# A change to a kernel

A Trainium2 kernel in raw Bass. Each change is traced through the code before it is run; then its result is given, and at the end why.

## The inputs

From the reference program:

~~~python
kernel_name = 'mk_adaln_ffn_d2_seqx_r4_0a4ad8'
~~~

The reference program's inputs, by name, type and shape:

~~~text
x: float32 [32, 64, 1024]
itok_B_0_15: int32 [32]
itok_B_2_6: int32 [32]
L0_cond_weights: float32 [16, 64, 64]
L0_ffn_W_base: float32 [1024, 1024]
L0_ffn_b_base: float32 [1024]
L0_ffn_enc0: float32 [32, 1024]
L0_ffn_enc1: float32 [8, 1024]
L0_ffn_coefs0: float32 [3, 1024, 32]
L0_ffn_coefs1: float32 [3, 1024, 8]
L0_ffn_mask0: bool [3, 1024, 32]
L0_ffn_mask1: bool [3, 1024, 8]
L1_cond_W_gate: float32 [2752, 1024]
L1_cond_W_up: float32 [2752, 1024]
L1_cond_W_down: float32 [1024, 2752]
L1_cond_A_gate: float32 [1, 16, 16, 1024]
L1_cond_B_gate: float32 [1, 16, 2752, 16]
L1_cond_A_up: float32 [1, 16, 16, 1024]
L1_cond_B_up: float32 [1, 16, 2752, 16]
L1_cond_A_down: float32 [1, 16, 16, 2752]
L1_cond_B_down: float32 [1, 16, 1024, 16]
L1_ffn_weight: float32 [1024, 1024]
L1_ffn_bias: float32 [1024]
~~~

## The kernel

This version passes the check below. Parts that the changes do not touch are left out, as marked.

~~~python
from contextlib import ExitStack
import concourse.bass as bass
from concourse import mybir
F32 = mybir.dt.float32
F32R = mybir.dt.float32r
U8 = mybir.dt.uint8
ALU = mybir.AluOpType
ACT = mybir.ActivationFunctionType
P = 128
H = 1024
KC = H // P
F = 2752
PT = 3
NQ = F // (P * PT)
TILES = NQ * PT
FB = NQ * P * PT
FR = F - FB
G = 512
S = 64
NB = 32
NG = NB * S // G
# ... lines 22 to 24 left out
RL = R0 + R1
# ... lines 26 to 30 left out
SPLIT_X, SPLIT_W, SPLIT_AG, SPLIT_AU, SPLIT_REM, SPLIT_GU, SPLIT_BD = 0, 4, 12, 13, 14, 15, 57
# ... lines 32 to 42 stand in the diff
PART_LOWS = PART_PIECES - 2
assert PIECES % 2 == 0 and PART_PIECES % 2 == 0
def first_of(name):
    return HEAD.index(name) if name in HEAD else len(HEAD) + (PART if name in PART else LAST).index(name)
def lows_before(c):
    return sum(not x.startswith("S") for x in (HEAD + PART)[:max(0, c)])
ACTS = TILES + 1
START = 1
CONSTS = 4
# ... lines 52 to 62 stand in the diff
    with ExitStack() as ctx:
        def sb(name, shape, dtype):
            return ctx.enter_context(nc.sbuf_tensor(name, shape, dtype))
        def sem(name):
            return ctx.enter_context(nc.semaphore(name))
        with ExitStack() as early:
            def early_sb(name, shape, dtype=F32):
                return early.enter_context(nc.sbuf_tensor(name, shape, dtype))[:]
# ... lines 71 to 76 left out
            coef, kept = ([early_sb(f"{name}{i}", [P, NE, KC * r]) for i, r in enumerate((R0, R1))]
# ... lines 78 to 90 stand in the diff
        mix = sb("mix", [P, 2, 3, P], F32R)
        mixed = turned[:].rearrange("p (s k t) -> p s k t", s=2, k=KC)
        signs = turned[:].rearrange("p (m o) -> p m o", m=KC)
        down_w = hidden[:, 0:6144].rearrange("p (s j m h) -> p s j m h", s=2, j=PT, m=KC)
        acts = hidden[:, 6144:9216].rearrange("p (s j t) -> p s j t", s=2, j=PT)
        down_later = hidden[:, 0:7168].rearrange("p (s m t) -> p s m t", s=2, m=KC - 1)
        down_first = lora_b[:].rearrange("p s j t f -> p (s j t f)")[:, 0:1024].rearrange("p (s t) -> p s t", s=2)
        nat = sb("nat", [P, NAT_SLOTS, H], F32)
        nat_a = sb("nat_a", [P, 2, 4, 256], F32)
        nat_b = sb("nat_b", [P, 2, 4, 2, PT * RANK], F32)
# ... lines 101 to 107 stand in the diff
        b_col = sb("b_col", [P, KC], F32)
        bias_col = sb("bias_col", [P, KC], F32)
        out_halves = [out_sb[:], nat_down[:].rearrange("p a b -> p (a b)")[:, 0:G // 32 * P]
                      .rearrange("p (n c) -> p n c", c=P)]
        ps = ctx.enter_context(nc.psum_tensor("ps", [P, 8, 512], F32))
# ... lines 113 to 120 left out
        nat_down_full, nat_b_full = sem("nat_down_full"), sem("nat_b_full")
        nat_a_full = [sem("nat_a_full0"), sem("nat_a_full1")]
        nat_b_rem_full, nat_ad_full, nat_sign_full = sem("nat_b_rem_full"), sem("nat_ad_full"), sem("nat_sign_full")
        pool_passed = sem("pool_passed")
        plain_hi, plain_lo = sem("plain_hi"), sem("plain_lo")
        piece_turned, piece_hi, piece_lo = sem("piece_turned"), sem("piece_hi"), sem("piece_lo")
        mix_hi, mix_lo = sem("mix_hi"), sem("mix_lo")
        mixed_psum, mixed_hi, mixed_lo = sem("mixed_psum"), sem("mixed_hi"), sem("mixed_lo")
        xt_copied = sem("xt_copied")
# ... lines 130 to 135 stand in the diff
        act_hi, act_lo = sem("act_hi"), sem("act_lo")
        down_psum, down_added = sem("down_psum"), sem("down_added")
        down_hi, down_lo = sem("down_hi"), sem("down_lo")
        out_psum, out_read = sem("out_psum"), sem("out_read")
        out_sum, out_turned = sem("out_sum"), sem("out_turned")
        out_stored = [sem("out_stored0"), sem("out_stored1")]
# ... lines 142 to 144 left out
        def piece_number(g, q, c):
            return PIECES * g + PART_PIECES * q + c
        def low_number(g, q, c):
            return LOW_PIECES * g + PART_LOWS * q + lows_before(c)
        @block.sync
        def _(sp):
# ... lines 151 to 195 left out
            def load_down(part):
                for fq in range(4):
                    sp.dma_start(nat_down[32 * fq:32 * fq + 32],
                                 down_rows[bass.ds(part, 1), fq].rearrange("a h b c -> (a h) b c"))\
                      .then_inc(nat_down_full, 16)
# ... lines 201 to 212 left out
            def load_x(g, p, ahead=None):
                n = NAT_X + p
                if p == 3:
                    free_nat(g, 0, n)
                elif ahead is not None:
                    sp.wait_ge(piece_turned, piece_number(ahead, NQ - 1, first_of(("U1", "G2", "U2")[p]) + 2))
                sp.dma_start(nat[:, n % NAT_SLOTS, :], x_rows[bass.ds(4 * g + p, 1)].rearrange("a p c -> (a p) c"))\
                  .then_inc(nat_full[n % NAT_SLOTS], 128)
            def load_weight(g, u):
                n = NAT_W + u
                free_nat(g, 0, n)
                sp.dma_start(nat[:, n % NAT_SLOTS, :], scratch[u]).then_inc(nat_full[n % NAT_SLOTS], 128)
            def store(g):
                for half in range(2):
                    sp.wait_ge(out_turned, START + 8 * g + 4 * half + 4)
# ... lines 228 to 249 stand in the diff
                        load_gate_up(g, q, NAT_GU + k, q, k)
                    for k in range(2):
                        load_gate_up(g, q, NAT_GU + PART_UNITS + k, q + 1, k)
                    sp.wait_ge(piece_turned, piece_number(g, q, first_of("D2") + 2))
# ... lines 254 to 276 left out
            for semaphore in out_stored:
                sp.sem_inc(semaphore, 64 * START)
            for u in range(KC):
                sp.wait_ge(w_stored[u], 16)
# ... lines 281 to 294 stand in the diff
        @block.gpsimd
        def _(pool):
            b_rows = [a[0, :, 0:FB, :].rearrange("a (q fq ff j) r -> q a ff fq (j r)", q=NQ, fq=4, j=PT)
# ... lines 298 to 304 stand in the diff
                pool.wait_ge(semaphore, value)
                pool.sem_inc(pool_passed, 1)
# ... lines 307 to 326 left out
            def load_rest(g):
                for b in range(GB):
                    i = chosen(lora_index, g, b)
                    for t in range(2):
# ... lines 331 to 338 stand in the diff
                    for t in range(2):
                        pool.dma_start(nat_b[32 * (b // 2):32 * (b // 2) + 32, t, :, b % 2, :],
                                       b_rows[t][bass.ds(part, 1), bass.ds(i, 1)].rearrange("q a f b c -> (q a f) b c"))\
# ... lines 342 to 350 left out
            def group(g):
                wait(piece_lo, START + LOW_PIECES * g)
                load_a(g, A_gate, 0)
                load_a(g, A_up, 1)
                load_b(g, 0)
# ... lines 356 to 361 stand in the diff
                    wait_turned(g, q - 1, "nextB", 3)
# ... lines 363 to 373 left out
        HALVES = ((slice(0, P // 2), slice(0, G // 2)), (slice(P // 2, P), slice(G // 2, G)))
        def rest_columns(kind):
            return lora_b_rem[:, kind].rearrange("p t (n f) -> p (t n) f", n=2)[:, 0::3, :]
        def bank_of(c):
            return ps[:, T_BANK + c % 2, :]
# ... lines 379 to 390 left out
        def _(act):
            def copy(dst, src):
                return act.activation(dst, src, ACT.Copy)
            def slot_read(g, q, m):
                if m < 3:
                    act.wait_ge(down_psum, START + DOWNS * g)
                elif m < SPLIT_W + 3:
                    act.wait_ge(mixed_psum, START + 8 * g + 2 * (m - 3) + 2)
                elif m < SPLIT_AG + 3:
                    act.wait_ge(x1_psum, 8 * g + m - 3 - SPLIT_W + 1)
                elif m < SPLIT_REM + 3:
                    act.wait_ge(rank_psum, 2 * g + m - 3 - SPLIT_AG + 1)
                elif m == SPLIT_REM + 3:
                    act.wait_ge(rest_psum, g + 1)
                else:
                    k = m - 3 - SPLIT_GU
                    act.wait_ge(up_psum if k % 2 else gate_psum, (START if k % 2 else 0) + TILES * g + PT * q + k // 2 + 1)
# ... lines 408 to 411 left out
            def piece(g, q, c, dst, src, func=ACT.Copy):
                act.wait_ge(piece_turned, piece_number(g, q, c) + 1)
                act.activation(dst, src, func).then_inc(piece_hi, 1)
# ... lines 415 to 420 left out
            def unit(g, q, name, m):
                c = first_of(name)
                slot_read(g, q, m)
                for half in range(2):
                    piece(g, q, c + half, split[:, m % SPLIT_SLOTS, 0, 512 * half:512 * half + 512], bank_of(c + half))
            def sign_unit(g, q, name, u):
                c = first_of(name)
                for half in range(2):
                    piece(g, q, c + half, sign_target(u, half),
# ... lines 430 to 436 stand in the diff
            def lora_b_tiles(g, q, name, part):
                c = first_of(name)
                act.wait_ge(up_psum, START + TILES * g + PT * part)
# ... lines 440 to 446 left out
            def mixing(g, e):
                p, kh = e // 2, e % 2
                b0, b1 = S1_BANKS[e % 3]
                src = ps[:, b0:b1, :].rearrange("p a (k n t) -> p (a k) n t", k=2, n=2)
                act.wait_ge(mixed_psum, START + 8 * g + e + 1)
                copy(acc[:, 4 * kh:4 * kh + 4, P * p:P * p + P], src[:, :, 1, :]).then_inc(xt_copied, 1)
                copy(mixed[:, 0, 4 * kh:4 * kh + 4, P * p:P * p + P], src[:, :, 0, :]).then_inc(mixed_hi, 1)
            def x1_tile(g, u):
                act.wait_ge(x1_sum, 8 * g + u + 1)
# ... lines 456 to 481 stand in the diff
                act_tile(g, q, 0)
                unit(g, q, "G2", SPLIT_GU + 4)
                down_tile(g, q, 1)
                unit(g, q, "U2", SPLIT_GU + 5)
# ... lines 486 to 495 stand in the diff
                sign_unit(g, q, "Sq", q)
# ... lines 497 to 519 left out
            def first_layer_all(g, making):
# ... lines 521 to 527 left out
                            lora_b_tiles(g, 0, "B", 0)
# ... lines 529 to 532 left out
                doubled(g, 0, c, [rest_columns(kind) for kind in range(2)],
# ... lines 534 to 546 stand in the diff
                act_rest(g)
                sign_unit(g, 0, "S6", 6)
                sign_unit(g, 0, "S7", 7)
                unit(g, 0, "G1", SPLIT_GU + 2)
# ... lines 551 to 561 stand in the diff
                    mixing_all(g + 1, True)
# ... lines 563 to 578 left out
        def _(dve):
            def lo(dst, full, hi):
                return dve.tensor_tensor(dst, full, hi.bitcast(F32), ALU.subtract)
# ... lines 582 to 585 left out
            def turn(g, q, c, dst, src):
                if c < 2:
                    dve.wait_ge(piece_lo, START + LOW_PIECES * g)
                else:
                    dve.wait_ge(piece_hi, piece_number(g, q, c - 1))
                    dve.wait_ge(piece_lo, START + low_number(g, q, c - 1))
                dve.transpose(dst, src).then_inc(piece_turned, 1)
            def piece_low(g, q, c, dst, src, hi):
                dve.wait_ge(piece_hi, piece_number(g, q, c) + 1)
                lo(dst, src, hi).then_inc(piece_lo, 1)
# ... lines 596 to 604 left out
            def unit_lows(g, q, c, m):
                s = m % SPLIT_SLOTS
                for half in range(2):
                    cols = slice(512 * half, 512 * half + 512)
                    piece_low(g, q, c + half, split[:, s, 1, cols], bank_of(c + half), split[:, s, 0, cols])
# ... lines 610 to 614 left out
            def adapter_unit(g, name, fill, m):
                dve.wait_ge(nat_a_full[fill], 128 * ((2, 1)[fill] * g + 1))
# ... lines 617 to 623 stand in the diff
                for half in range(2):
                    if c + half >= 2:
                        dve.wait_ge(piece_hi, piece_number(g, q, c + half - 1))
                        dve.wait_ge(piece_lo, START + low_number(g, q, c + half - 1))
                    for m4 in range(4):
                        for hq in range(4):
# ... lines 630 to 636 stand in the diff
                turn_unit(g, 0, first_of(f"S{6 + i}"), nat[:, n % NAT_SLOTS, :])
            def sign_part(g, q):
                dve.wait_ge(nat_sign_full, 64 * ((NQ - 1) * g + q + 1))
# ... lines 640 to 646 stand in the diff
                         rows[:, 4 * half:4 * half + 4, :, :, j])
                for half in range(2):
# ... lines 649 to 677 stand in the diff
                rows = nat_b[:].rearrange("p t fq s (j r) -> p j (t fq) r s", j=PT)
# ... lines 679 to 703 left out
            def x1_total(g, u):
                dve.wait_ge(x1_psum, 8 * g + u + 1)
                dve.wait_ge(xt_copied, 8 * g + 8)
                dve.scalar_tensor_tensor(out=acc[:, u, :], in0=ps[:, X1_BANKS[u], :], scalar=b_col[:, u:u + 1],
                                         in1=acc[:, u, :], op0=ALU.add, op1=ALU.add).then_inc(x1_sum, 1)
            def x1_low(g, u):
# ... lines 710 to 737 stand in the diff
                dve.wait_ge(gate_read, n + 1)
                dve.wait_ge(act_lo, START + n)
# ... lines 740 to 757 stand in the diff
            def part(g, q, last):
# ... lines 759 to 764 left out
                act_tile(g, q, 1)
# ... lines 766 to 792 stand in the diff
                dve.scalar_tensor_tensor(out=gated[:], in0=ps[:, OUT_BANKS[o], :], scalar=bias_col[:, o:o + 1],
                                         in1=x1[:, 0, o, :].bitcast(F32), op0=ALU.add, op1=ALU.add).then_inc(out_read, 1)
# ... lines 795 to 857 left out
            def first_layer_all(g, making):
                for u in range(KC):
# ... lines 860 to 866 left out
                            lora_b_tiles(g, 0, "B", 0)
# ... lines 868 to 871 left out
                    else:
                        weight_unit(g, 0, "REM", NAT_REM, SPLIT_REM)
                    x1_low(g, u)
# ... lines 875 to 888 stand in the diff
                with dve.Fori(0, NQ - 1) as q:
# ... lines 890 to 893 left out
                if not last:
                    mixing_ahead(g + 1)
# ... lines 896 to 902 stand in the diff
# ... lines 903 to 907 left out
            for s in range(2):
                dve.tensor_copy(mix[:, s, 1, :], act_f[:, 0:P]).then_inc(const_set, 1)
# ... lines 910 to 915 stand in the diff
# ... lines 916 to 921 left out
        def _(pe):
            def product(dst, a, b, first, last):
                pe.matmul(dst, a[0], b[0], start=first, stop=False)
                pe.matmul(dst, a[0], b[1], start=False, stop=False)
                return pe.matmul(dst, a[1], b[0], start=False, stop=last)
            def stationary(m, k):
                return [split[:, m % SPLIT_SLOTS, s, P * k:P * k + P] for s in range(2)]
# ... lines 929 to 975 left out
            def rank(g, n):
                wait_unit(g, 0, ("AG", "AU")[n])
                pe.wait_ge(x1_sum, 8 * g + (6, 7)[n])
                of_x1(ps[:, (2, 0)[n], :], SPLIT_AG + n, True, lambda k: pe.wait_ge(x1_lo, 8 * g + k + 1))\
                    .then_inc(rank_psum, 1)
            def gate_up_rest(g):
# ... lines 982 to 984 left out
                pe.wait_ge(piece_lo, START + low_number(g, 0, first_of("BREM") + 1))
                pe.wait_ge(rank_lo, START + 3 * g + 2)
# ... lines 987 to 1007 stand in the diff
            def gate_up_adapter(g, q, k):
                t, j = k % 2, k // 2
                if k == 0:
                    pe.wait_ge(piece_lo, START + low_number(g, q - 1, first_of("nextB") + 3))
                adapter_product(ps[:, k % 3, :], [lora_b[:, kind, j, t, :] for kind in range(3)], t, True)\
                    .then_inc(up_psum if t else gate_psum, 1)
            def part_gate_up(g, q):
                gate_up_adapter(g, q, 0)
                for k, name in enumerate(("nextU0", "nextG1", "U1", "G2", "U2"), 1):
                    gate_up_weight(g, q, k, name, q if k > 2 else q - 1)
# ... lines 1018 to 1060 stand in the diff
                                   start=(m == 0 and s == 0), stop=(m == KC - 1 and s == 1))
                if m == KC - 1:
                    mm.then_inc(out_psum, 1)
# ... lines 1064 to 1103 left out
            def group(g, last):
                for n in range(2):
# ... lines 1106 to 1112 stand in the diff
                    down_part(g, q, False)
                part_gate_up(g, NQ - 1)
# ... lines 1115 to 1150 left out
    row = np.arange(P)
# ... lines 1152 to 1179 left out
~~~

## The check

Each version is built for the chip and then run in the instruction-level simulator with its race detector on. The run must end, and the outputs must be finite and agree with the reference within bounds. A version can fail by a data race, a semaphore race, a deadlock, NaN or inf, wrong values, a read of memory that it has not written, or a refusal by the build. The simulator fills memory that was never written with NaN and refuses most reads of bytes that still belong to an earlier tile.

## Change 1, to the kernel above

~~~diff
--- before.py
+++ after.py
@@ -32,11 +32,11 @@
 SPLIT_UNITS = 60
 PART_UNITS = 6
 assert NAT_UNITS % NAT_SLOTS == SPLIT_UNITS % SPLIT_SLOTS == PART_UNITS % NAT_SLOTS == 0
-HEAD = (["B"] * 3 + ["AG"] * 2 + ["AU"] * 2 + ["REM"] * 2 + ["BREM"] + ["DREM"] * 2 + ["ADREM"]
+HEAD = (["B"] * 3 + ["AG"] * 2 + ["AU"] * 2 + ["REM"] * 2 + ["BREM"] + ["ADREM"]
         + ["G0"] * 2 + ["U0"] * 2 + ["S6"] * 2 + ["S7"] * 2 + ["G1"] * 2)
 PART = (["U1"] * 2 + ["D0"] * 2 + ["G2"] * 2 + ["D1"] * 2 + ["U2"] * 2 + ["D2"] * 2 + ["AD"] + ["nextG0"] * 2
         + ["Sq"] * 2 + ["nextB"] * 3 + ["nextU0"] * 2 + ["nextG1"] * 2)
-LAST = PART[:13] + ["BD"] * 2
+LAST = PART[:13] + ["BD"] * 2 + ["DREM"] * 2
 PART_PIECES = len(PART)
 PIECES = len(HEAD) + (NQ - 1) * PART_PIECES + len(LAST)
 LOW_PIECES = PIECES - 2 * KC
@@ -52,11 +52,13 @@
 S1_BANKS = ((0, 2), (2, 4), (4, 6))
 OUT_BANKS = (0, 1, 2, 6, 7, 3, 4, 5)
 X1_BANKS = (6, 7, 2, 0, 1, 2, 0, 1)
-DOWN_ORDER = (8, 0, 1, 2, 3, 4, 5, 6, 7)
+STAGE = 2 + KC
+DOWNS = STAGE * NQ
+DOWN_BANKS = (3, 4, 5, 3, 4, 5, 3, 4, 5, 3)
+LAST_BANKS = (3, 4, 5, 0, 1, 2, 3, 4, 5, 3)
+ADDED = STAGE
 BASE_SLOTS = 4
-DOWNS = 9 * (1 + NQ)
 T_BANK = 6
-D_BANK = 3
 def build_layers(nc, x, cond_index, lora_index, cond_w, W_base, b_base, enc0, enc1, coefs, masks, fourier, scratch,
                  W_gate, W_up, W_down, A_gate, B_gate, A_up, B_up, A_down, B_down, sign_w, bias, identity,
                  own_batch, out):
@@ -78,13 +80,17 @@
                           for name in ("coef", "kept"))
             coef_mask = [early_sb(f"coef_mask{i}", [P, NE, KC * r], U8) for i, r in enumerate((R0, R1))]
             enc = early_sb("enc", [RL, H])
+        with ExitStack() as late:
+            late.enter_context(nc.sbuf_tensor("below_out", [P, 2 * KC * G + 7168], F32))
+            out_sb = late.enter_context(nc.sbuf_tensor("out_sb", [P, G // 32, P], F32))
         x1 = sb("x1", [P, 2, KC, G], F32R)
         hidden = sb("hidden", [P, 9216], F32R)
         lora_b = sb("lora_b", [P, 3, PT, 2, P], F32R)
         lora_t = sb("lora_t", [P, 2, 2, G], F32R)
-        lora_ad = sb("lora_ad", [P, 2, PT, P], F32R)
+        lora_ad = sb("lora_ad", [P, PT, 4, 64], F32R)
+        ad_rest = sb("ad_rest", [P, 2, 64], F32R)
+        rest_in = sb("rest_in", [P, 2, G], F32R)
         nat_down = sb("nat_down", [P, 32, 96], F32)
-        out_sb = sb("out_sb", [P, G // 32, P], F32)
         turned = sb("turned", [P, 2 * KC * G], F32R)
         split = sb("split", [P, SPLIT_SLOTS, 2, H], F32R)
         lora_b_rem = sb("lora_b_rem", [P, 3, 2, P], F32R)
@@ -101,7 +107,7 @@
         nat_b_rem = sb("nat_b_rem", [P, 2, 2, 2, RANK], F32)
         nat_ad = sb("nat_ad", [P, 4, 96], F32)
         nat_c = sb("nat_c", [P, 4, P], F32)
-        acc = sb("acc", [P, 9, G], F32)
+        acc = sb("acc", [P, 10, G], F32)
         gated = sb("gated", [P, G], F32)
         act_f = sb("act_f", [P, G], F32)
         own_sb = sb("own_sb", [P, GB], F32)
@@ -130,6 +136,8 @@
         x1_psum, x1_sum, x1_hi, x1_lo = sem("x1_psum"), sem("x1_sum"), sem("x1_hi"), sem("x1_lo")
         rank_psum = sem("rank_psum")
         rank_sum, rank_hi, rank_lo = sem("rank_sum"), sem("rank_hi"), sem("rank_lo")
+        ranks_added, ranks_moved, ranks_whole = sem("ranks_added"), sem("ranks_moved"), sem("ranks_whole")
+        acc_zeroed = sem("acc_zeroed")
         rest_psum, rest_moved = sem("rest_psum"), sem("rest_moved")
         gate_psum, up_psum = sem("gate_psum"), sem("up_psum")
         gate_read, up_read = sem("gate_read"), sem("up_read")
@@ -228,22 +236,24 @@
                     for hq in range(4):
                         sp.dma_start(out_rows[bass.ds(g, 1), hq, half].rearrange("a t n c -> (a t) n c"),
                                      out_halves[half][32 * hq:32 * hq + 32]).then_inc(out_stored[half], 16)
+            def load_down_rest(g):
+                sp.wait_ge(piece_turned, piece_number(g, NQ - 1, first_of("D2") + 2))
+                for quadrant in range(4):
+                    sp.dma_start(nat_down[32 * quadrant:32 * quadrant + 32, :, 0:32], down_rest[quadrant % 2])\
+                      .then_inc(nat_down_full, 16)
             def group(g):
                 free_nat(g, 0, NAT_REM)
                 for t in range(2):
                     for hq in range(4):
                         sp.dma_start(nat_quadrant(hq, NAT_REM)[:, 2 * t:2 * t + 2, :], rest_rows[t][hq])\
                           .then_inc(nat_full[NAT_REM % NAT_SLOTS], 16)
-                sp.wait_ge(out_stored[1], 64 * (START + g))
-                for fq in range(2):
-                    sp.dma_start(nat_down[32 * fq:32 * fq + 32, :, 0:32], down_rest[fq]).then_inc(nat_down_full, 32)
                 for k in range(2):
                     load_gate_up(g, 0, NAT_FIRST[k], 0, k)
+                sp.wait_ge(out_stored[1], 64 * (START + g))
+                load_down(0)
                 for i in range(2):
                     load_sign(g, i)
                 load_gate_up(g, 0, NAT_FIRST[2], 0, 2)
-                sp.wait_ge(piece_turned, piece_number(g, 0, first_of("DREM") + 2))
-                load_down(0)
                 with sp.Fori(0, NQ - 1) as q:
                     load_sign_part(g, q)
                     for k in range(3, 6):
@@ -281,14 +291,17 @@
                 load_weight(0, u)
             with sp.Fori(0, NG - 1) as g:
                 group(g)
-                for p in range(4):
+                for p in range(3):
                     load_x(g + 1, p, g)
+                load_down_rest(g)
+                load_x(g + 1, 3, g)
                 load_weight(g + 1, 0)
                 load_weight(g + 1, 1)
                 store(g)
                 for u in range(2, KC):
                     load_weight(g + 1, u)
             group(NG - 1)
+            load_down_rest(NG - 1)
             store(NG - 1)
             for s in range(2):
                 sp.wait_ge(out_stored[s], 64 * (START + NG))
@@ -298,7 +311,7 @@
                       for a in (B_gate, B_up)]
             b_rest = [a[0, :, FB:F, :].rearrange("a (fq ff) r -> a ff fq r", fq=2) for a in (B_gate, B_up)]
             ad_rows = A_down[0, :, :, 0:FB].rearrange("a r (q fq c) -> q a fq r c", q=NQ, fq=4)
-            ad_rest = A_down[0, :, :, FB:F].rearrange("a r (fq c) -> a fq r c", fq=2)
+            ad_last = A_down[0, :, :, FB:F].rearrange("a r (fq c) -> a fq r c", fq=2)
             def chosen(table, g, b):
                 return pool.value_load(table[:, bass.ds(GB * g + b, 1)], min_val=0, max_val=NAD - 1)
             def wait(semaphore, value):
@@ -331,8 +344,10 @@
                         pool.dma_start(nat_b_rem[32 * (b // 2):32 * (b // 2) + 32, t, :, b % 2, :],
                                        b_rest[t][bass.ds(i, 1)].rearrange("a f b c -> (a f) b c"))\
                             .then_inc(nat_b_rem_full, 16)
-                    pool.dma_start(nat_ad[b % 2:64:2, b // 2, 0:32],
-                                   ad_rest[bass.ds(i, 1)].rearrange("a f r c -> (a f) r c")).then_inc(nat_ad_full, 16)
+                    for half in range(2):
+                        pool.dma_start(nat_ad[64 * half + b % 2:64 * half + 64:2, b // 2, 0:32],
+                                       ad_last[bass.ds(i, 1)].rearrange("a f r c -> (a f) r c"))\
+                            .then_inc(nat_ad_full, 16)
             def load_b(g, part):
                 for b in range(GB):
                     i = chosen(lora_index, g, b)
@@ -356,6 +371,9 @@
                 load_rest(g)
                 wait_turned(g, 0, "AG", 2)
                 load_b_down(g)
+                wait(x1_lo, KC * (g + 1))
+                for half in range(2):
+                    pool.memset(acc[:, 5 * half:5 * half + 5, :], 0.0).then_inc(acc_zeroed, 1)
                 wait_turned(g, 0, "ADREM", 1)
                 load_ad(g, 0)
                 with pool.Fori(0, NQ - 1) as q:
@@ -430,7 +448,7 @@
                           bank_of(c + half).rearrange("p (m o) -> p m o", m=4), ACT.Sign)
             def down_tile(g, q, j):
                 c = first_of(f"D{j}")
-                act.wait_ge(down_psum, START + DOWNS * g + 9 * (q + 1))
+                act.wait_ge(down_psum, START + DOWNS * g + STAGE * q)
                 for half in range(2):
                     piece(g, q, c + half, down_w[:, 0, j, 4 * half:4 * half + 4, :],
                           bank_of(c + half).rearrange("p (m h) -> p m h", m=4))
@@ -456,26 +474,44 @@
                 copy(x1[:, 0, u, :], acc[:, u, :]).then_inc(x1_hi, 1)
             def rank(g, n):
                 act.wait_ge(rank_sum, 3 * g + n + 1)
-                if n == 2:
-                    act.wait_ge(up_psum, START + TILES * (g + 1))
-                if n < 2:
-                    for rows, tokens in HALVES:
-                        copy(lora_t[rows, n, 1, tokens], act_f[rows, tokens])
-                copy(lora_t[:, n % 2, 0, :], act_f[:]).then_inc(rank_hi, 1)
+                for rows, tokens in HALVES:
+                    copy(lora_t[rows, n, 1, tokens], act_f[rows, tokens])
+                copy(lora_t[:, n, 0, :], act_f[:]).then_inc(rank_hi, 1)
+            def down_ranks(g):
+                act.wait_ge(ranks_added, g + 1)
+                for (rows, tokens), (other, _) in zip(HALVES, HALVES[::-1]):
+                    last = copy(gated[rows, tokens], act_f[other, tokens])
+                last.then_inc(ranks_moved, 1)
+                act.wait_ge(rank_sum, 3 * g + 3)
+                for rows, tokens in HALVES:
+                    last = copy(rest_in[rows, 0, tokens], act_f[rows, tokens])
+                last.then_inc(rank_hi, 1)
             def act_rest(g):
                 act.wait_ge(up_read, START + ACTS * g)
                 act.wait_ge(rest_psum, g + 1)
-                act.activation(gated[0:64, :], ps[0:64, 1, :], ACT.Silu).then_inc(gate_read, 1)
+                for (_, tokens), (other, _) in zip(HALVES, HALVES[::-1]):
+                    last = act.activation(gated[other, tokens], ps[0:64, 1, tokens], ACT.Silu)
+                last.then_inc(gate_read, 1)
                 act.wait_ge(rank_lo, START + 3 * g + 2)
-                copy(act_f[0:64, :], ps[64:128, 1, :]).then_inc(rest_moved, 1)
+                copy(act_f[0:64, 256:512], ps[64:128, 1, 256:512]).then_inc(rest_moved, 1)
                 act.wait_ge(up_read, START + ACTS * g + 1)
-                copy(acts[0:64, 0, 0, :], act_f[0:64, :]).then_inc(act_hi, 1)
+                for (_, tokens), (other, _) in zip(HALVES, HALVES[::-1]):
+                    last = copy(rest_in[other, 0, tokens], act_f[other, tokens])
+                last.then_inc(act_hi, 1)
             def act_tile(g, q, j):
                 act.wait_ge(up_read, START + ACTS * g + PT * q + j + 1)
                 act.wait_ge(gate_psum, TILES * g + PT * q + j + 1)
                 act.activation(gated[:], ps[:, 2 * j % 3, :], ACT.Silu).then_inc(gate_read, 1)
                 act.wait_ge(up_read, START + ACTS * g + PT * q + j + 2)
                 copy(acts[:, 0, j, :], act_f[:]).then_inc(act_hi, 1)
+            def last_weights(g, q, name, slot_of):
+                c = first_of(name)
+                for half in range(2):
+                    cols = slice(512 * half, 512 * half + 512)
+                    act.wait_ge(piece_turned, piece_number(g, q, c + half) + 1)
+                    for i, (rows, _) in enumerate(HALVES):
+                        last = copy(split[rows, slot_of(i), 0, cols], bank_of(c + half)[rows])
+                    last.then_inc(piece_hi, 1)
             def part(g, q, last):
                 unit(g, q, "U1", SPLIT_GU + 3)
                 down_tile(g, q, 0)
@@ -486,10 +522,14 @@
                 act_tile(g, q, 1)
                 down_tile(g, q, 2)
                 c = first_of("AD")
-                piece(g, q, c, lora_ad[:, 0].rearrange("p j a -> p (j a)"), bank_of(c)[:, 0:PT * P])
+                piece(g, q, c, lora_ad[:, :, 0::3, :],
+                      bank_of(c)[:, 0:PT * P].rearrange("p (j h r) -> p j h r", j=PT, h=2))
                 if last:
-                    unit(g, q, "BD", SPLIT_BD - PART_UNITS * q)
+                    for m in (SPLIT_BD, SPLIT_BD + 1):
+                        slot_read(g, q, m - PART_UNITS * q)
+                    last_weights(g, q, "BD", lambda half: half)
                     act_tile(g, q, 2)
+                    last_weights(g, q, "DREM", lambda half: 1 - half)
                     return
                 unit(g, q, "nextG0", SPLIT_GU + 6)
                 act_tile(g, q, 2)
@@ -534,13 +574,13 @@
                         bank_of(c)[:, 0:P].rearrange("p (t f) -> p t f", t=2))
             def group(g, last):
                 act.wait_ge(x1_psum, 8 * g + KC)
+                act.wait_ge(out_stored[0], 64 * (START + g))
                 rank(g, 0)
-                c = first_of("DREM")
-                for half in range(2):
-                    piece(g, 0, c + half, down_w[0:64, 0, 0, 4 * half:4 * half + 4, :],
-                          bank_of(c + half)[0:64].rearrange("p (m h) -> p m h", m=4))
                 c = first_of("ADREM")
-                piece(g, 0, c, lora_ad[0:64, 0, 0, :], bank_of(c)[0:64, 0:P])
+                act.wait_ge(piece_turned, piece_number(g, 0, c) + 1)
+                for i, ((_, _), (other, _)) in enumerate(zip(HALVES, HALVES[::-1])):
+                    last = copy(ad_rest[other, i, :], bank_of(c)[other, 64 * i:64 * i + 64])
+                last.then_inc(piece_hi, 1)
                 rank(g, 1)
                 unit(g, 0, "G0", SPLIT_GU)
                 unit(g, 0, "U0", SPLIT_GU + 1)
@@ -551,11 +591,11 @@
                 with act.Fori(0, NQ - 1) as q:
                     part(g, q, False)
                 part(g, NQ - 1, True)
-                rank(g, 2)
+                down_ranks(g)
                 for m in range(KC):
                     if m == 1:
                         act.wait_ge(down_psum, START + DOWNS * (g + 1))
-                    act.wait_ge(down_added, DOWNS * g + 9 * NQ + DOWN_ORDER.index(m) + 1)
+                    act.wait_ge(down_added, ADDED + DOWNS * (g + 1) - KC + m + 1)
                     copy(down(0, m), acc[:, m, :]).then_inc(down_hi, 1)
                 if not last:
                     mixing_ahead(g + 1)
@@ -617,7 +657,16 @@
                 c = first_of(name)
                 turn_unit(g, 0, c, nat_a[:, fill].rearrange("p b c -> p (b c)"))
                 unit_lows(g, 0, c, m)
-            def b_down_unit(g, q, m):
+            def last_lows(g, q, name, slot_of):
+                c = first_of(name)
+                for half in range(2):
+                    cols = slice(512 * half, 512 * half + 512)
+                    dve.wait_ge(piece_hi, piece_number(g, q, c + half) + 1)
+                    for i, (rows, _) in enumerate(HALVES):
+                        last = lo(split[rows, slot_of(i), 1, cols], bank_of(c + half)[rows],
+                                  split[rows, slot_of(i), 0, cols])
+                    last.then_inc(piece_lo, 1)
+            def b_down_unit(g, q):
                 dve.wait_ge(nat_a_full[0], 128 * (2 * g + 2))
                 c = first_of("BD")
                 rows = nat_a[:, 0].rearrange("p a c -> p (a c)").rearrange("p (q m s r) -> p m q r s", q=4, m=KC, s=2)
@@ -630,7 +679,7 @@
                             t = dve.transpose(bank_of(c + half)[:, P * m4 + 32 * hq:P * m4 + 32 * hq + 32],
                                               rows[:, 4 * half + m4, hq])
                     t.then_inc(piece_turned, 1)
-                unit_lows(g, q, c, m)
+                last_lows(g, q, "BD", lambda half: half)
             def sign_unit(g, i):
                 n = NAT_SIGN + i
                 dve.wait_ge(nat_full[n % NAT_SLOTS], nat_filled(g, 0, n))
@@ -640,7 +689,7 @@
                 turn_unit(g, q, first_of("Sq"), nat_a[:, 1].rearrange("p b c -> p (b c)"))
             def down_tile(g, q, j):
                 c = first_of(f"D{j}")
-                dve.wait_ge(nat_down_full, 64 * (8 * g + q + 2))
+                dve.wait_ge(nat_down_full, 64 * (8 * g + q + 1))
                 rows = nat_down[:].rearrange("p (q m) (f j) -> p m q f j", q=4, j=PT)
                 for half in range(2):
                     turn(g, q, c + half, bank_of(c + half).rearrange("p (m q h) -> p m q h", m=4, q=4),
@@ -649,29 +698,28 @@
                     ms = slice(4 * half, 4 * half + 4)
                     piece_low(g, q, c + half, down_w[:, 1, j, ms, :], bank_of(c + half).rearrange("p (m h) -> p m h", m=4),
                               down_w[:, 0, j, ms, :])
-            def down_rest(g):
+            def down_rest(g, q):
                 c = first_of("DREM")
-                dve.wait_ge(nat_down_full, 64 * (8 * g + 1))
-                rows = nat_down[0:64, :, 0:32].rearrange("p (q m) f -> p m q f", q=4)
-                for half in range(2):
-                    turn(g, 0, c + half, bank_of(c + half)[0:64].rearrange("p (m q h) -> p m q h", m=4, q=4),
+                dve.wait_ge(nat_down_full, 64 * (8 * g + 8))
+                rows = nat_down[:, :, 0:32].rearrange("p (q m) f -> p m q f", q=4)
+                for half in range(2):
+                    turn(g, q, c + half, bank_of(c + half).rearrange("p (m q h) -> p m q h", m=4, q=4),
                          rows[:, 4 * half:4 * half + 4])
-                for half in range(2):
-                    ms = slice(4 * half, 4 * half + 4)
-                    piece_low(g, 0, c + half, down_w[0:64, 1, 0, ms, :],
-                              bank_of(c + half)[0:64].rearrange("p (m h) -> p m h", m=4), down_w[0:64, 0, 0, ms, :])
             def a_down_rest(g):
                 c = first_of("ADREM")
-                dve.wait_ge(nat_ad_full, 128 * (8 * g + 1))
-                turn(g, 0, c, bank_of(c)[0:64, 0:P].rearrange("p (b a) -> p b a", b=4), nat_ad[0:64, :, 0:32])
-                piece_low(g, 0, c, lora_ad[0:64, 1, 0, :], bank_of(c)[0:64, 0:P], lora_ad[0:64, 0, 0, :])
+                dve.wait_ge(nat_ad_full, 128 * (9 * g + 2))
+                turn(g, 0, c, bank_of(c)[:, 0:P].rearrange("p (b a) -> p b a", b=4), nat_ad[:, :, 0:32])
+                dve.wait_ge(piece_hi, piece_number(g, 0, c) + 1)
+                for i, ((_, _), (other, _)) in enumerate(zip(HALVES, HALVES[::-1])):
+                    last = lo(ad_rest[other, 1 - i, :], bank_of(c)[other, 64 * i:64 * i + 64], ad_rest[other, i, :])
+                last.then_inc(piece_lo, 1)
             def a_down_tiles(g, q):
                 c = first_of("AD")
-                dve.wait_ge(nat_ad_full, 128 * (8 * g + q + 2))
+                dve.wait_ge(nat_ad_full, 128 * (9 * g + q + 3))
                 turn(g, q, c, bank_of(c)[:, 0:PT * P].rearrange("p (j b a) -> p j b a", j=PT, b=4),
                      nat_ad[:].rearrange("p b (f j) -> p j b f", j=PT))
-                piece_low(g, q, c, lora_ad[:, 1].rearrange("p j a -> p (j a)"), bank_of(c)[:, 0:PT * P],
-                          lora_ad[:, 0].rearrange("p j a -> p (j a)"))
+                piece_low(g, q, c, lora_ad[:, :, 1:3, :],
+                          bank_of(c)[:, 0:PT * P].rearrange("p (j h r) -> p j h r", j=PT, h=2), lora_ad[:, :, 0::3, :])
             def lora_b_tiles(g, q, name, part):
                 c = first_of(name)
                 dve.wait_ge(nat_b_full, 256 * (NQ * g + part + 1))
@@ -710,28 +758,46 @@
                 dve.wait_ge(x1_hi, 8 * g + u + 1)
                 lo(x1[:, 1, u, :], acc[:, u, :], x1[:, 0, u, :]).then_inc(x1_lo, 1)
             def rank(g, n):
-                if n < 2:
-                    dve.wait_ge(rank_psum, 2 * g + n + 1)
-                    src = ps[:, (2, 0)[n], :]
-                else:
-                    dve.wait_ge(down_added, DOWNS * g + 9 * NQ + 1)
-                    src = acc[:, 8, :]
+                dve.wait_ge(rank_psum, 2 * g + n + 1)
+                src = ps[:, (2, 0)[n], :]
                 dve.wait_ge(rank_lo, START + 3 * g + n)
-                dve.wait_ge(act_lo, START + ACTS * g + (ACTS if n == 2 else 0))
+                dve.wait_ge(act_lo, START + ACTS * g)
                 dve.tensor_tensor(act_f[:].rearrange("p (b s) -> p b s", b=GB), src.rearrange("p (b s) -> p b s", b=GB),
                                   own_sb[:].unsqueeze(2).to_broadcast([P, GB, S]), ALU.mult).then_inc(rank_sum, 1)
                 dve.wait_ge(rank_hi, 3 * g + n + 1)
-                if n < 2:
-                    for (rows, tokens), (to, _) in zip(HALVES, HALVES[::-1]):
-                        last = lo(lora_t[to, n, 1, tokens], act_f[rows, tokens], lora_t[rows, n, 0, tokens])
-                else:
-                    last = lo(lora_t[:, 0, 1, :], act_f[:], lora_t[:, 0, 0, :])
+                for (rows, tokens), (to, _) in zip(HALVES, HALVES[::-1]):
+                    last = lo(lora_t[to, n, 1, tokens], act_f[rows, tokens], lora_t[rows, n, 0, tokens])
+                last.then_inc(rank_lo, 1)
+            def down_columns(g):
+                dve.wait_ge(down_added, ADDED + DOWNS * (g + 1) - KC)
+                dve.wait_ge(act_lo, START + ACTS * (g + 1))
+                dve.tensor_tensor(act_f[:].rearrange("p (h t) -> p h t", h=2), acc[:, KC:, 0:256], acc[:, KC:, 256:512],
+                                  ALU.add).then_inc(ranks_added, 1)
+            def down_ranks(g):
+                dve.wait_ge(ranks_moved, g + 1)
+                for rows, tokens in HALVES:
+                    last = dve.tensor_tensor(act_f[rows, tokens], act_f[rows, tokens], gated[rows, tokens], ALU.add)
+                last.then_inc(ranks_whole, 1)
+                dve.wait_ge(ranks_whole, g + 1)
+                for i, (rows, tokens) in enumerate(HALVES):
+                    t = act_f[rows, tokens].rearrange("p (b s) -> p b s", b=4)
+                    last = dve.tensor_tensor(t, t, own_sb[rows, 4 * i:4 * i + 4].unsqueeze(2).to_broadcast([64, 4, S]),
+                                             ALU.mult)
+                last.then_inc(rank_sum, 1)
+                dve.wait_ge(rank_hi, 3 * g + 3)
+                for rows, tokens in HALVES:
+                    last = lo(rest_in[rows, 1, tokens], act_f[rows, tokens], rest_in[rows, 0, tokens])
                 last.then_inc(rank_lo, 1)
             def act_rest(g):
+                dve.wait_ge(gate_read, ACTS * g + 1)
                 dve.wait_ge(rest_moved, g + 1)
-                dve.tensor_tensor(act_f[0:64, :], gated[0:64, :], act_f[0:64, :], ALU.mult).then_inc(up_read, 1)
+                dve.tensor_tensor(act_f[64:128, 0:256], ps[64:128, 1, 0:256], gated[64:128, 0:256], ALU.mult)
+                dve.tensor_tensor(act_f[0:64, 256:512], gated[0:64, 256:512], act_f[0:64, 256:512], ALU.mult)\
+                   .then_inc(up_read, 1)
                 dve.wait_ge(act_hi, ACTS * g + 1)
-                lo(acts[0:64, 1, 0, :], act_f[0:64, :], acts[0:64, 0, 0, :]).then_inc(act_lo, 1)
+                for (_, tokens), (other, _) in zip(HALVES, HALVES[::-1]):
+                    last = lo(rest_in[other, 1, tokens], act_f[other, tokens], rest_in[other, 0, tokens])
+                last.then_inc(act_lo, 1)
             def act_tile(g, q, j):
                 n = ACTS * g + PT * q + j + 1
                 dve.wait_ge(up_psum, START + TILES * g + PT * q + j + 1)
@@ -740,18 +806,12 @@
                 dve.tensor_tensor(act_f[:], ps[:, (2 * j + 1) % 3, :], gated[:], ALU.mult).then_inc(up_read, 1)
                 dve.wait_ge(act_hi, n + 1)
                 lo(acts[:, 1, j, :], act_f[:], acts[:, 0, j, :]).then_inc(act_lo, 1)
-            def down_add(g, stage, i):
-                n = DOWNS * g + 9 * stage + i + 1
-                m = DOWN_ORDER[i]
+            def down_add(g, q, i, banks=DOWN_BANKS):
+                n = DOWNS * g + STAGE * q + i + 1
+                row = (KC + i) % STAGE
                 dve.wait_ge(down_psum, START + n)
-                src = ps[:, D_BANK + i % 3, :]
-                if isinstance(stage, int) and stage == 0:
-                    dve.wait_ge(x1_lo, 8 * g + KC)
-                    dve.wait_ge(rank_lo, START + 3 * g)
-                    dve.tensor_copy(acc[:, m, :], src).then_inc(down_added, 1)
-                else:
-                    dve.wait_ge(down_added, n - 9)
-                    dve.tensor_tensor(acc[:, m, :], src, acc[:, m, :], ALU.add).then_inc(down_added, 1)
+                dve.wait_ge(down_added, ADDED + n - STAGE)
+                dve.tensor_tensor(acc[:, row, :], ps[:, banks[i], :], acc[:, row, :], ALU.add).then_inc(down_added, 1)
             def down_low(g, m):
                 dve.wait_ge(down_hi, 8 * g + m + 1)
                 lo(down(1, m), acc[:, m, :], down(0, m)).then_inc(down_lo, 1)
@@ -766,27 +826,31 @@
                 down_tile(g, q, 2)
                 a_down_tiles(g, q)
                 if last:
-                    b_down_unit(g, q, SPLIT_BD)
+                    b_down_unit(g, q)
                     act_tile(g, q, 2)
-                    down_add(g, q + 1, 0)
-                    rank(g, 2)
-                    for i in range(1, 9):
-                        down_add(g, q + 1, i)
-                        if i == 5:
+                    down_rest(g, q)
+                    for i in range(2):
+                        down_add(g, q, i, LAST_BANKS)
+                    down_columns(g)
+                    last_lows(g, q, "DREM", lambda half: 1 - half)
+                    down_ranks(g)
+                    for i in range(2, STAGE):
+                        down_add(g, q, i, LAST_BANKS)
+                        if i == 6:
                             down_low(g, 0)
                     return
                 weight_unit(g, q, "nextG0", NAT_GU + 6, SPLIT_GU + 6)
                 act_tile(g, q, 2)
                 sign_part(g, q)
                 lora_b_tiles(g, q, "nextB", q + 1)
-                for i in range(3):
-                    down_add(g, q + 1, i)
+                for i in range(4):
+                    down_add(g, q, i)
                 weight_unit(g, q, "nextU0", NAT_GU + 7, SPLIT_GU + 7)
-                for i in range(3, 5):
-                    down_add(g, q + 1, i)
+                for i in range(4, 6):
+                    down_add(g, q, i)
                 weight_unit(g, q, "nextG1", NAT_GU + 8, SPLIT_GU + 8)
-                for i in range(5, 9):
-                    down_add(g, q + 1, i)
+                for i in range(6, STAGE):
+                    down_add(g, q, i)
             def out_tile(g, o, dst):
                 dve.wait_ge(out_psum, START + 8 * g + o + 1)
                 dve.wait_ge(out_sum, START + 8 * g + o)
@@ -875,14 +939,13 @@
                 lora_b_rest(g)
             def group(g, last):
                 rank(g, 0)
-                down_rest(g)
                 a_down_rest(g)
                 rank(g, 1)
                 weight_unit(g, 0, "G0", NAT_FIRST[0], SPLIT_GU)
                 weight_unit(g, 0, "U0", NAT_FIRST[1], SPLIT_GU + 1)
                 act_rest(g)
-                for i in range(9):
-                    down_add(g, 0, i)
+                dve.wait_ge(acc_zeroed, 2 * g + 2)
+                dve.wait_ge(out_stored[0], 64 * (START + g))
                 sign_unit(g, 0)
                 sign_unit(g, 1)
                 weight_unit(g, 0, "G1", NAT_FIRST[2], SPLIT_GU + 2)
@@ -896,7 +959,7 @@
                 for half in range(2):
                     dve.wait_ge(out_stored[half], 64 * (START + g))
                     if half:
-                        dve.wait_ge(piece_turned, piece_number(g, NQ - 1, first_of("D2") + 2))
+                        dve.wait_ge(piece_turned, piece_number(g, NQ - 1, first_of("DREM") + 2))
                     for o in range(4 * half, 4 * half + 4):
                         out_tile(g, o, out_halves[half][:, :, 32 * (o % 4):32 * (o % 4) + 32])
                 if not last:
@@ -910,6 +973,7 @@
             dve.wait_ge(const_set, CONSTS)
             for semaphore in (piece_lo, mix_lo, up_read, out_read, out_sum, out_turned, rank_lo, act_lo):
                 dve.sem_inc(semaphore, START)
+            dve.sem_inc(down_added, ADDED)
             mixing_ahead(0, adapter_sum)
             mixing_all(0, False)
             effective_weight()
@@ -987,21 +1051,13 @@
                 for t in range(2):
                     mm = adapter_product(ps[:, 1, :], [lora_b_rem[:, kind, t, :] for kind in range(3)], t, t == 1)
                 mm.then_inc(rest_psum, 1)
-            def down_rest(g):
-                pe.wait_ge(piece_lo, START + low_number(g, 0, first_of("ADREM") + 1))
-                pe.wait_ge(act_lo, START + ACTS * g + 1)
-                for i in range(9):
-                    m = DOWN_ORDER[i]
-                    if i >= 3:
-                        pe.wait_ge(down_added, DOWNS * g + i - 2)
-                    w = [(down_w[0:64, s, 0, m, :] if m < KC else lora_ad[0:64, s, 0, :]) for s in range(2)]
-                    product(ps[:, D_BANK + i % 3, :], w, [acts[0:64, s, 0, :] for s in range(2)], True, True)\
-                        .then_inc(down_psum, 1)
             def gate_up_weight(g, q, k, name, in_part):
                 t, j = k % 2, k // 2
                 pe.wait_ge(piece_lo, START + low_number(g, in_part, first_of(name) + 2))
                 if t == 0:
                     pe.wait_ge(up_read, START + ACTS * g + PT * q + j)
+                elif j == 0:
+                    pe.wait_ge(up_read, START + ACTS * g + PT * q + 1)
                 else:
                     pe.wait_ge(gate_read, ACTS * g + PT * q + j + 1)
                 of_x1(ps[:, k % 3, :], SPLIT_GU + k, False)
@@ -1018,43 +1074,60 @@
                     gate_up_adapter(g, q, k)
             def down_part(g, q, last):
                 pe.wait_ge(piece_lo, START + low_number(g, q, first_of("AD") + 1))
+                banks = LAST_BANKS if last else DOWN_BANKS
+                def ranks(half, js, stop):
+                    tokens = HALVES[half][1]
+                    for j in js:
+                        mm = pe.matmul(ps[:, banks[half], :].rearrange("p (s t) -> p s t", s=2),
+                                       lora_ad[:, j, 2 * half:2 * half + 2, :].rearrange("p b r -> p (b r)"),
+                                       acts[:, :, j, tokens], start=(j == 0), stop=(stop and j == PT - 1))
+                    return mm
+                def ranks_rest(half):
+                    rows, tokens = HALVES[1 - half][0], HALVES[half][1]
+                    return pe.matmul(ps[:, banks[half], :].rearrange("p (s t) -> p s t", s=2),
+                                     ad_rest[rows].rearrange("p b r -> p (b r)"), rest_in[rows, :, tokens],
+                                     start=False, stop=True)
                 def tiles(i, js, stop=True):
-                    m = DOWN_ORDER[i]
                     for j in js:
-                        w = [(down_w[:, s, j, m, :] if m < KC else lora_ad[:, s, j, :]) for s in range(2)]
-                        mm = product(ps[:, D_BANK + i % 3, :], w, [acts[:, s, j, :] for s in range(2)],
-                                     j == 0, stop and j == PT - 1)
+                        mm = product(ps[:, banks[i], :], [down_w[:, s, j, i - 2, :] for s in range(2)],
+                                     [acts[:, s, j, :] for s in range(2)], j == 0, stop and j == PT - 1)
                     return mm
-                def adapter(i):
-                    product(ps[:, D_BANK + i % 3, :], stationary(SPLIT_BD, DOWN_ORDER[i]),
-                            [lora_t[:, 0, s, :] for s in range(2)], False, True).then_inc(down_psum, 1)
+                def last_products(i):
+                    for half, (_, tokens) in enumerate(HALVES):
+                        mm = product(ps[:, banks[i], tokens], stationary(SPLIT_BD + half, i - 2),
+                                     [rest_in[:, s, tokens] for s in range(2)], False, half == 1)
+                    mm.then_inc(down_psum, 1)
                 def bank_read(i):
-                    pe.wait_ge(down_added, DOWNS * g + 9 * (q + 1) + i - 2)
+                    pe.wait_ge(down_added, ADDED + DOWNS * g + STAGE * q + max(0, i - 2))
                 pe.wait_ge(act_lo, START + ACTS * g + PT * q + 3)
-                for i in range(3):
-                    bank_read(i)
-                    tiles(i, (0, 1))
+                bank_read(0)
+                for half in range(2):
+                    ranks(half, (0, 1), False)
+                tiles(2, (0, 1))
                 pe.wait_ge(act_lo, START + ACTS * g + PT * q + 4)
                 if not last:
-                    for i in range(3):
-                        tiles(i, (2,)).then_inc(down_psum, 1)
-                    for i in range(3, 9):
+                    for half in range(2):
+                        ranks(half, (2,), True).then_inc(down_psum, 1)
+                    tiles(2, (2,)).then_inc(down_psum, 1)
+                    for i in range(3, STAGE):
                         bank_read(i)
                         tiles(i, range(PT)).then_inc(down_psum, 1)
                     return
-                tiles(0, (2,)).then_inc(down_psum, 1)
-                for i in (1, 2):
-                    tiles(i, (2,), False)
-                bank_read(3)
-                tiles(3, range(PT), False)
+                for half in range(2):
+                    ranks(half, (2,), False)
+                    ranks_rest(half).then_inc(down_psum, 1)
+                tiles(2, (2,), False)
+                pe.wait_ge(up_read, START + ACTS * (g + 1))
+                for i in (3, 4, 5):
+                    tiles(i, range(PT), False)
                 pe.wait_ge(piece_lo, START + LOW_PIECES * (g + 1))
                 pe.wait_ge(rank_lo, START + 3 * g + 3)
-                for i in (1, 2, 3):
-                    adapter(i)
-                for i in range(4, 9):
+                for i in (2, 3, 4, 5):
+                    last_products(i)
+                for i in range(6, STAGE):
                     bank_read(i)
                     tiles(i, range(PT), False)
-                    adapter(i)
+                    last_products(i)
             def sign_product(g, o, m):
                 for s in range(2):
                     mm = pe.matmul(ps[:, OUT_BANKS[o], :], signs[:, m, P * o:P * o + P], down(s, m),
@@ -1106,7 +1179,6 @@
                     rank(g, n)
                 gate_up_rest(g)
                 gate_up_weight(g, 0, 0, "G0", 0)
-                down_rest(g)
                 with pe.Fori(0, NQ - 1) as q:
                     part_gate_up(g, q)
                     gate_up_weight(g, q + 1, 0, "nextG0", q)
~~~

### Trace

1. The diff, hunk by hunk.
- Piece lists: `DREM` moves from `HEAD` to the end of `LAST`.
- Constants: `STAGE = 10`, `DOWNS = 70`, `DOWN_BANKS`, `LAST_BANKS`, `ADDED`; `DOWN_ORDER` and `D_BANK` go.
- Buffers: `out_sb` is laid in a closed stack over `below_out`; `lora_ad` is reshaped; `ad_rest` and `rest_in` are new; `acc` has 10 rows.
- Semaphores: `ranks_added`, `ranks_moved`, `ranks_whole`, `acc_zeroed`.
- sync: `load_down_rest` goes to the group's end, `load_down(0)` moves up.
- gpsimd: `nat_ad` gets the rest on both halves; `acc` is memset.
- ACT and DVE: new `down_ranks`, `last_weights`, `last_lows`, `down_columns`, changed `act_rest`, `down_add`.
- PE: rest stage removed, `down_part` rewritten, one `up_read` wait added.

2. Piece arithmetic. NQ = 7 and FR = 2752 - 2688 = 64. HEAD has 21 pieces, PART 24, LAST 17, so PIECES = 21 + 144 + 17 = 182, even as asserted. S pieces are 4 + 12 = 16 = `2 * KC`, so `LOW_PIECES` is right. `lows_before` indexes PART even for LAST: for DREM1 (index 16) `turn` asks `low_number(c - 1)`, index 15, which counts PART[:15], none of them S. PART[15] is "Sq", but no printed line asks for index 16 in LAST. The count closes.

3. Space and alias. Words per partition: -2048 (`out_sb`) + 128 + 1024 + 512 is a decrease of 384. `below_out` is 8192 + 7168 words, so with x1 of 8192 words from the same base `out_sb` covers hidden[7168:9216]. `down_later` ends at 7168, so it is clear of it. `acts` s0 j2 and all of s1 lie under it. Can acts of the next group overwrite an unsent output? ACT and DVE both have `out_stored[0], 64 * (START + g)` before the first `act_tile`. Can `out_tile` overwrite acts still being read? It waits `out_psum`, behind every down product on PE, whose matmuls complete in order. Closed both ways.

4. nat_down. Each load adds 64; parts q = 0..6 need `64 * (8 * g + q + 1)`, the rest needs `8 * g + 8`. `load_down_rest` waits D2 + 2 of part 6, so the buffer is read. DVE writes it as output half 1 only after `first_of("DREM") + 2`; the next `load_down(0)` waits `out_stored[1]`. sync reaches the rest after `load_x` 0..2, whose U1, G2 and U2 turns precede D2, so no cycle forms.

5. nat_ad. The rest adds 8 * 2 * 16 = 256 and seven loads add 128 each, 1152 = 128 * 9. The waits `9 * g + 2` and `9 * g + q + 3` match. Both 64-partition halves are filled, so the 128-partition transpose reads only written bytes.

6. Hi and lo placement. `ad_rest[64:128]` holds [hi, lo] for columns 0:64, `ad_rest[0:64]` holds [lo, hi] for columns 64:128. `lora_ad` slots are hi, lo, lo, hi. `ranks(half)` writes 128 output rows by [s, 256]; half 0 has hi in rows 0:64, half 1 has hi in rows 64:128. Adding the column halves in `down_columns`, then the row halves through `gated`, gives half 0 in rows 0:64 and half 1 in rows 64:128, which is HALVES. `own_sb[rows, 4 * i:4 * i + 4]` masks the right batches.

7. rest_in and split. SPLIT_BD = 57; with three slots, as `m < 3` suggests, slots 0 and 1 (SPLIT_SLOTS itself is left out). Slot 0 gets BD in rows 0:64 and DREM in 64:128; slot 1 the reverse. `rest_in` for tokens 0:256 has ranks in rows 0:64 and the rest activations in 64:128, so the contraction of 128 is consistent. The slots' old readers: m - 36 = 21, 22 give k = 3 (U1) and k = 4 (G2), the last units in slots 0 and 1. Both waits precede BD's copies and DREM's.

8. `ranks_rest` reads rest_in[64:128, :, 0:256] or rest_in[0:64, :, 256:512]; ACT's `down_ranks` writes the other two quarters. No overlap. `last_products` waits `rank_lo` at 3g + 3 and all of `piece_lo`.

9. acc. Does the memset hit a pending read? `wait(x1_lo, KC * (g + 1))` follows ACT's copy and DVE's subtraction of all eight rows; rows 8 and 9 were read in the prior group. `acc_zeroed` at 2g + 2 gates the first `down_add`. `pool_passed` gains one increment per group.

10. `down_added`. It starts at 10; `ADDED + n - STAGE` = n, meaning the add ten earlier is finished, and the row is the same row. `down_psum`: ten per part, and the last part gives 2 + 8. Row (8 + i) % 10 gives 8, 9, 0..7, matching `i - 2`. ACT's count for m = 0 is three adds into the last stage, so i = 2 has been added.

11. Banks. Ordinary part: i = 9 in bank 3 waits seven adds, i = 6 included. Last part: i = 3, 4, 5 take banks 0, 1, 2 after `up_read` at `START + ACTS * (g + 1)`, all tiles read. Can an output product then overwrite bank 0 before add 3? `bank_read(9)` already required seven adds, so banks 0 to 2 are drained. Banks 3 to 5 in the output stage depend on left-out lines. U0 into bank 1 now has `elif j == 0` waiting for the rest's `up_read`, which closes the new DVE read of bank 1. In `act_rest`, ACT and DVE both read bank 1, but DVE waits `rest_moved`.

12. PE rules. Each accumulation group has its own bank when it opens with start; `last_products` uses start False inside an open bank, so written bits add. The two 64-row matmuls go to different banks, 3 and 4. The surrounding full-array ones take every row group.

13. Deadlock in the last part. PE gives ranks; DVE adds 0 and 1, then `down_columns`, DREM lows, `down_ranks`; ACT does BD, tile 2, DREM, then `down_ranks`, the same order. PE waits `piece_lo` and `rank_lo`, neither of which needs a later PE product. DVE's `down_low(g, 0)` needs only add 2 on ACT's side. No cycle.

14. act_f and gated. `ranks_added` orders ACT's moves after DVE's sum; `ranks_moved` orders the in-place add; `ranks_whole` covers DVE's own read after write; `rank_hi` orders the subtraction after ACT. gated's last tile read is behind `up_read`, which ACT waited.

15. Weighing. No fault is found in printed lines. The riskiest access is `out_sb` over `acts`, closed by the `out_stored[0]` waits. Residual risk is in left-out output-stage waits. The forecast is a pass.

Verdict before the run: it passes the check (chance of passing: 77 in 100).

### Result

The version deadlocked.

~~~text
DeadlockException: Deadlock detected!
simulate(): machine quiescent with 6 timeline(s) still parked — deadlock:
  The program has branches, so an instruction said to be still to come may never run.
  Core 0: DVE is stuck at I-5836 (TensorTensor, kernel.py:621): plain_hi (Sem140) is 12 and must be >= 13. Everything found on this core that adds to it has run; ACT I-3877 (Activation, kernel.py:411) is the last in program order.
  Core 0: ACT is stuck at I-10064 (FusedRegOps, just before kernel.py:411): x1_psum (Sem151) is 8 and must be >= 16. PE I-8573 (Matmult, kernel.py:990) would add 1, but comes 194 instructions after I-10146, where PE is stuck; 7 more instructions would add to it.
  Core 0: PE is stuck at I-10146 (FusedRegOps, just before kernel.py:1009): plain_lo (Sem141) is 12 and must be >= 13. DVE I-5836 (TensorTensor, kernel.py:621) would add 1, but DVE is stuck at it; 11 more instructions would add to it.
  Core 0: SP is stuck at I-9700 (FusedRegOps, just before kernel.py:227): plain_lo (Sem141) is 12 and must be >= 13. DVE I-5836 (TensorTensor, kernel.py:621) would add 1, but DVE is stuck at it; 11 more instructions would add to it.
  Core 0: PL is stuck at I-1625 (EventSemaphore, just before kernel.py:316): piece_turned (Sem142) is 182 and must be >= 187. DVE I-4970 (StreamTranspose, kernel.py:632) adds 1 on each pass of its loop, and DVE is stuck in that loop at I-5836; 113 more instructions would add to it.
~~~

## Trying a fix

DVE wants `plain_hi` 13 and has 12; the message finds no ACT instruction left to add to it. ACT waits for `x1_psum` 16 before a copy, which matches `8 * g + KC` at g = 1 in its `group`. So ACT went round its group loop without the next group's mixing. In ACT's `group(g, last)` the change writes `last = copy(ad_rest[other, i, :], ...)`. That overwrites the parameter with an instruction object, which is likely truthy, so at build time `if not last:` drops `mixing_ahead(g + 1)` and `mixing_all(g + 1, True)`. DVE, PE, SP and Pool then wait in a chain. The repair must leave the parameter intact, so the local gets another name. The other printed uses of `last` as a local are in functions without that parameter.

~~~diff
--- before.py
+++ after.py
@@ -580,6 +580,6 @@
                 act.wait_ge(piece_turned, piece_number(g, 0, c) + 1)
                 for i, ((_, _), (other, _)) in enumerate(zip(HALVES, HALVES[::-1])):
-                    last = copy(ad_rest[other, i, :], bank_of(c)[other, 64 * i:64 * i + 64])
-                last.then_inc(piece_hi, 1)
+                    moved = copy(ad_rest[other, i, :], bank_of(c)[other, 64 * i:64 * i + 64])
+                moved.then_inc(piece_hi, 1)
                 rank(g, 1)
                 unit(g, 0, "G0", SPLIT_GU)
~~~

With `moved` as the local name, `last` keeps its value and ACT emits the next group's mixing, so `plain_hi` can reach 13. No count or buffer size changes. Group 0 reached `piece_turned` 182, its full count, which supports the new piece order. The remaining risk is a race or wrong value from group 1 on, where `out_sb` over `acts` and the reused `acc` meet left-out waits. A pass is more likely than not. Chance of passing: 77 in 100.

The patched version passed the check.

The pass confirms that the rebound `last` was the fault and that nothing else stopped this check; the patched version was not run on a chip. Reading the instruction object as "likely truthy" was a guess that the result bears out. The patch cures the fault, adds no wait and gives up no part of the change.

## Why change 1 failed

The rule is Python's, seen in the code: a parameter rebound inside a function stays rebound, and a build-time `if` then decides on the new value. DVE's and PE's own `last` stay intact, so they still expect the mixing. Before the change the inline `piece(g, 0, c, ...)` call bound nothing, which kept the flag safe. On a chip (not run) the same instructions would be missing and the waits unsatisfiable, which the Trainium skill's page "Debugging Trainium Hangs" lists as a usual cause of a hang.

The trace in hindsight. No step visited the binding of `last` in ACT's `group`. Step 6 checked where `ad_rest` puts its values but not the name that the copy was assigned to. Step 13 closed "No cycle" for the last part only, and step 15 put the residual risk in left-out lines. Step 15's "No fault is found in printed lines" is false: the rebinding and the later `if not last:` are both printed in the diff. Assumed unchecked was that each `last = copy(...)` is a harmless local. That holds in `down_ranks`, `act_rest` and `last_weights`, while the `ADREM` loop is written inline under `def group(g, last)`. The patched version passes with that one name changed.

The recounted numbers hold: 182 pieces, -384 words, 1152 = 128 * 9 and ten `down_psum` increments per part.

To carry over. When a change inlines a loop that assigns a temporary into a function body, check that name against the function's parameters and their later uses. A build-time flag that is overwritten can drop one engine's instructions while the other engines still wait for them.
